# A change to a kernel

A Trainium2 kernel in raw Bass. Each change is traced through the code before it is run; then its result is given, and at the end why.

## The inputs

The reference program's inputs, by name, type and shape:

~~~text
L0_attn_hidden_states: float32 [8, 256, 256]
L0_attn_Wq: float32 [2048, 256]
L0_attn_Wk: float32 [2048, 256]
L0_attn_Wv: float32 [4096, 256]
L0_attn_Wo: float32 [256, 4096]
L0_attn_Wq_conv: float32 [2048, 128, 4]
L0_attn_bq_conv: float32 [2048]
L0_attn_Wk_conv: float32 [2048, 128, 4]
L0_attn_bk_conv: float32 [2048]
L0_attn_Wg: float32 [16, 256]
L0_attn_bg: float32 [16]
L0_attn_Wb: float32 [16, 256]
L0_attn_bb: float32 [16]
L0_ffn_gate_w: float32 [256, 7]
L0_ffn_expert_bias: float32 [7]
L0_ffn_shared_w1: float32 [1, 256, 256]
L0_ffn_shared_w2: float32 [1, 128, 256]
L0_ffn_routed_w1: float32 [7, 256, 256]
L0_ffn_routed_w2: float32 [7, 128, 256]
L1_attn_w_qkv: float32 [768, 256]
L1_attn_w_swiglu: float32 [2048, 256]
L1_attn_w_out: float32 [256, 1024]
L1_ffn_gate_w: float32 [8, 256]
L1_ffn_w1: float32 [8, 176, 256]
L1_ffn_w2: float32 [8, 176, 256]
L1_ffn_w3: float32 [8, 256, 176]
L1_ffn_sw1: float32 [352, 256]
L1_ffn_sw2: float32 [352, 256]
L1_ffn_sw3: float32 [256, 352]
L2_attn_wq: float32 [256, 256]
L2_attn_bq: float32 [256]
L2_attn_wk: float32 [256, 256]
L2_attn_bk: float32 [256]
L2_attn_wv: float32 [256, 256]
L2_attn_bv: float32 [256]
L2_attn_wo: float32 [256, 256]
L2_attn_bo: float32 [256]
L2_ffn_Wsh_up: float32 [2, 256, 128]
L2_ffn_Wsh_down: float32 [2, 128, 256]
L2_ffn_Wrt_up: float32 [16, 256, 128]
L2_ffn_Wrt_down: float32 [16, 128, 256]
L2_ffn_W_router: float32 [256, 16]
L3_attn_Wq: float32 [16, 256]
L3_attn_Wk: float32 [16, 256]
L3_attn_Wog: float32 [256, 256]
L3_attn_Wig: float32 [256, 256]
L3_attn_g_weight: float32 [256]
L3_ffn_W_router: float32 [8, 256]
L3_ffn_W_sgate: float32 [1, 256]
L3_ffn_Ws_gate_up: float32 [256, 1408]
L3_ffn_Ws_down: float32 [704, 256]
L3_ffn_We_gate_up: float32 [8, 256, 352]
L3_ffn_We_down: float32 [8, 176, 256]
~~~

## The kernel

This version passes the check below. Parts that the changes do not touch are left out, as marked.

~~~python
import concourse.bass as bass
from concourse import mybir
from contextlib import ExitStack
F32 = mybir.dt.float32
F32R = mybir.dt.float32r
BF16 = mybir.dt.bfloat16
I32 = mybir.dt.int32
F16 = mybir.dt.float16
ACT = mybir.ActivationFunctionType
ALU = mybir.AluOpType
AX = mybir.AxisListType
P = 128
B, S, D = 8, 256, 256
T = B * S
NT = T // P
KC = D // P
W = 512
NW = T // W
# ... lines 19 to 33 left out
PIECES = 4
# ... lines 35 to 40 left out
NH, HD = 32, 8
# ... lines 42 to 52 left out
        self.J, self.act, self.scale = J, act, scale
        self.cols = 2 * KC * P + D
class Sparse:
    def __init__(self, E, F, J, pre, act, gated, router):
        self.E, self.F, self.J, self.pre, self.act, self.gated, self.router = E, F, J, pre, act, gated, router
# ... lines 58 to 60 left out
        self.hid = F // self.HC
        self.piece = 608 if gated else 512
        self.per = 2 if gated else 1
        self.ecols = self.piece * self.per
        self.base = J * self.cols
        self.width = self.base + E * self.ecols
        self.pieces = J + E * self.per
        self.blocks = (2 * T + E * (P - 1)) // P
        self.steps = NW * J
        self.early = pre * J
        self.late = self.steps - self.early
    def added_in(self, w):
        return max(0, (w + 1) * self.J - self.early)
    def front_of(self, g):
        return max(self.slot_of(GROUP * g + GROUP - 1), self.late + g)
    def slot_of(self, t):
        return max(1 + t // 2, self.added_in(t // (W // P)))
class Stage:
    def __init__(self, kind, name, before, tailed):
        self.kind, self.name = kind, name
# ... lines 81 to 86 stand in the diff
FFNS = {
    'L0': Layer(J=L0_E + 1, act=ACT.Silu, scale=0.5),
    'AFT': Layer(J=L1_DFF // P, act=ACT.Silu, scale=1.0),
}
MOES = {
# ... lines 92 to 105 left out
GROUP = W // P
GROUPS = NT // GROUP
STAGES = ['ffn:L0','attn0','ffn:L0','moe:L1','attn1','ffn:AFT','moe:L1','moe:L2','attn2','moe:L2','moe:L3','attn3','moe:L3']
def build(nc, d, out):
    with ExitStack() as ctx:
# ... lines 111 to 115 left out
        class Region:
            def __init__(self, lo, hi):
                self.hi, self.at = hi, lo
            def put(self, name, shape, dt=F32):
                t = nc.alloc_sbuf_tensor_at(name, shape, dt, offset=self.at)
                self.at += size_of(shape, dt)
                assert self.at <= self.hi, (name, self.at - self.hi)
                return t
# ... lines 124 to 154 left out
        IDX = main.put('IDX', [P, NBP], I32)
        EBI = main.put('EBI', [1, NBP], I32)
        xn0 = main.at
        XN = main.put('XN', [P, NT, D])
        a0, a1 = main.at, nc.sbuf_usable_end
# ... lines 160 to 165 stand in the diff
        sg0 = r.at
        SG = r.put('SG', [112, T], BF16)
        LG = r.put('LG', [P, NT, 16])
        LE = r.put('LE', [P, NT, 16])
        RK = r.put('RK', [P, NT, 16])
        SCW = Region(sg0, r.at).put('SCW', [P, NT, 112])
# ... lines 172 to 179 left out
        r = Region(sc0, a1)
        KEPT = r.put('KEPT', [P, L0_E, NT])
        KW = r.put('KW', [P, L0_E, NT])
        r = Region(xn0, a0)
        GS = r.put('GS', [P, 2, W])
# ... lines 185 to 190 stand in the diff
        MCR = r.put('MCR', [P, 3 * P + 2 * NT + 16 * NT + 16])
        r = Region(xn0, a0)
        SGS = r.put('SGS', [P, 2, W])
        SHH = r.put('SHH', [P, 2, W], F32R)
        SHL = r.put('SHL', [P, 2, W], F32R)
        xn3 = r.at
        XNR = r.put('XNR', [P, GROUP, D])
        MXG = Region(xn3, a0).put('MXG', [P, XGS, D])
        r = Region(a0, a1)
# ... lines 200 to 202 left out
        PRD = Region(r.at, a1).put('PRD', [P, 2, NT, 16])
# ... lines 204 to 215 left out
        MS = r.put('MS', [P, 2, NT])
# ... lines 217 to 231 left out
        LGS = r.put('LGS', [32, 2, 2 * P])
# ... lines 233 to 327 left out
        bank = [ctx.enter_context(nc.psum_tensor(f'bank{i}', [P, W], F32)) for i in range(8)]
# ... lines 329 to 338 left out
        x_done = sem('x_done')
        dve_step = sem('dve_step')
        ln_var, ln_sd, ln_rs = sem('ln_var'), sem('ln_sd'), sem('ln_rs')
        xn_ready, turned, xt_hi, xt_lo = sem('xn_ready'), sem('turned'), sem('xt_hi'), sem('xt_lo')
        logits, lg_sb = sem('logits'), sem('lg_sb')
# ... lines 344 to 355 left out
        up_done, act_done, prod_done, h_done = sem('up_done'), sem('act_done'), sem('prod_done'), sem('h_done')
        hh_done, h_ready, down_done = sem('hh_done'), sem('h_ready'), sem('down_done')
# ... lines 358 to 381 left out
            'gqb', 'gs_done', 'gs_masked', 'at_sb', 'go_done', 'go_kept', 'go_turned', 'go_hi', 'go_lo', 'gg_done', 'gg_sum', 'gg_silu', 'gg_sq'))
        gw_hi = sem('gw_hi')
        gg_gate, os_done = sem('gg_gate'), sem('os_done')
        stages = []
# ... lines 386 to 392 stand in the diff
            if kind == 'ffn':
                pieces += st.f.J
                steps += NW * st.f.J
                gates += NW * st.f.J
                l0 += name == 'L0'
                xd += NW
            if kind == 'moe':
                pieces += st.m.pieces
                steps += st.m.steps
                gates += st.m.steps * st.m.gated
                moe += 1
                added += NW
                blocks += st.m.blocks
                xd += NT
            rt += st.routed
            if name != 'AFT':
                ln += 1
                tr += 1
# ... lines 411 to 430 left out
        def f32(ap):
            return ap.bitcast(F32)
# ... lines 433 to 439 left out
        RING = (6, 7, 4, 5)
        TURN_BANKS = (6, 7, 2, 3)
        HALF = NT // 2
        def tiles_of(g):
            return range(GROUP * g, GROUP * (g + 1)), slice(GROUP * g, GROUP * (g + 1))
        def rows_of(st, t):
            return XNR[:, t % GROUP, :] if st.tailed else XN[:, t, :]
        def banks_of(st):
            return TURN_BANKS if st.routed else RING
# ... lines 449 to 455 stand in the diff
            for t in tiles:
                last = nc.vector.bn_aggr(MV[:, t, :], ST6[:, t, :])
            step(last)
            nc.vector.tensor_scalar(VE[:, part], MV[:, part, 1], LN_EPS, None, ALU.add).then_inc(ln_var, 1)
        def front_root(act, st, g):
            act.wait_ge(ln_var, GROUPS * st.ln + g + 1)
            nc.scalar.activation(SD[:, tiles_of(g)[1]], VE[:, tiles_of(g)[1]], ACT.Sqrt).then_inc(ln_sd, 1)
        def front_deviations(dve, st, g):
            part = tiles_of(g)[1]
            dve.wait_ge(ln_sd, GROUPS * st.ln + g + 1)
            step(nc.vector.reciprocal(RS[:, part], SD[:, part]))
            nc.vector.scalar_tensor_tensor(NB[:, part], MV[:, part, 0], -1.0, RS[:, part], ALU.mult, ALU.mult).then_inc(ln_rs, 1)
        def front_norm(act, st, g):
            act.wait_ge(ln_rs, GROUPS * st.ln + g + 1)
            if st.tailed and g:
                act.wait_ge(turned, st.tr * HALF + 2 * g)
                if st.kind == 'moe':
                    act.wait_ge(xn_out, 16 * (GROUPS * st.moe + g))
            for t in tiles_of(g)[0]:
                nc.scalar.activation(rows_of(st, t), X[:, t, :], ACT.Identity, bias=NB[:, t:t + 1],
                                     scale=RS[:, t:t + 1]).then_inc(xn_ready, 1)
        def front_store(act, st, g):
# ... lines 478 to 495 stand in the diff
                    front_moments(dve, st, g)
                if 1 <= g < GROUPS + 1:
                    front_deviations(dve, st, g - 1)
                if g >= 2 and st.kind != 'attn1':
                    front_low(dve, st, 2 * g - 4)
                    front_low(dve, st, 2 * g - 3)
        def front_scalar(act, st):
            for g in range(GROUPS + 3):
                if g < GROUPS:
                    front_root(act, st, g)
                if 1 <= g < GROUPS + 1:
                    front_norm(act, st, g - 1)
                    if st.kind == 'moe':
                        front_store(act, st, g - 1)
                for p in (2 * g - 4, 2 * g - 3):
                    if 0 <= p < HALF and st.kind != 'attn1':
                        front_high(act, st, p)
                for p in (2 * g - 6, 2 * g - 5):
                    if 0 <= p < HALF and st.routed:
# ... lines 515 to 531 left out
        def turn_pair(o, src, p, slots):
            for k in range(KC):
                for q in range(2):
                    last = nc.tensor.transpose(o[:, (2 * k + q) * P:(2 * k + q + 1) * P],
                                               src[:, (2 * p + q) % slots, k * P:(k + 1) * P], ID)
            last.then_inc(turned, 1)
        def pair_high(act, o, n, p):
            act.wait_ge(turned, n * HALF + p + 1)
            nc.scalar.activation(XTH[:, :, p * 2 * P:(p + 1) * 2 * P], o[:, :].rearrange('p (k t) -> p k t', k=KC),
                                 ACT.Copy).then_inc(xt_hi, 1)
        def pair_low(dve, o, n, p):
            dve.wait_ge(xt_hi, n * HALF + p + 1)
            part = slice(p * 2 * P, (p + 1) * 2 * P)
            nc.vector.tensor_tensor(XTL[:, :, part], o[:, :].rearrange('p (k t) -> p k t', k=KC), f32(XTH[:, :, part]),
                                    ALU.subtract).then_inc(xt_lo, 1)
        def turn_tensor(pe, n, src, ready, before):
            for p in range(HALF):
                pe.wait_ge(ready, before + 2 * p + 2)
                if p >= len(RING):
                    pe.wait_ge(xt_lo, n * HALF + p - len(RING) + 1)
# ... lines 552 to 593 left out
        def scores0_kept(eng, st, half, q):
            eng.wait_ge(l0_turned, 4 * st.l0 + half + 1)
            part = SC[:, (2 * half + q) * W:(2 * half + q + 1) * W]
            if q == 0:
                nc.scalar.activation(part, bank[4][0:112, :], ACT.Copy).then_inc(l0_copied, 1)
# ... lines 599 to 603 left out
        def route0_vector(dve, st):
            dve.wait_ge(r_logits, HALF * (st.rt + 1))
# ... lines 606 to 639 left out
        def keep0_weights(dve, st, product):
# ... lines 641 to 648 left out
            step(nc.vector.tensor_tensor(flat(KEPT), flat(KEPT), total(1), ALU.subtract))
# ... lines 650 to 656 left out
        def at(eng, b, scale, plus):
            return b * scale + plus if isinstance(b, int) else eng.snap(b * scale + plus)
        def up_tensor(pe, st, j, a, tok):
            ff = st.f
            pe.wait_ge(w_ready, st.pieces + j + 1)
            for m in range(2):
                for k in range(KC):
# ... lines 664 to 736 stand in the diff
                w, j = (s, 0) if s < NW else expert_of(s - NW)
                if s >= 2:
                    pe.wait_ge(h_done, st.steps + s - 1)
                up_tensor(pe, st, j, s % 2, w * W).then_inc(up_done, 1)
            def shared_out(w):
# ... lines 742 to 748 stand in the diff
                    pe.wait_ge(shared_done, NW * (st.l0 + 1))
                if i == 1:
                    pe.wait_ge(l0_made, 6 * (st.l0 + 1))
# ... lines 752 to 758 stand in the diff
            up(2)
            scores0_tensor(pe, st, 1)
            up(3)
            for n in range(SEARCH):
# ... lines 763 to 772 left out
            for i in range(EXPERTS):
                if EARLY_UPS + 3 + i < NW + EXPERTS:
                    up(EARLY_UPS + 3 + i)
                down(i)
        def l0_scalar(act, st):
            front_scalar(act, st)
            route0_scalar(act, st)
            def silu(s):
                act.wait_ge(up_done, st.steps + s + 1)
                nc.scalar.activation(GS[:, s % 2, :], bank[s % 2][:, :], ACT.Silu).then_inc(act_done, 1)
            def shared_high(w):
                if w >= 2:
                    act.wait_ge(down_done, st.steps + w - 1)
                act.wait_ge(h_done, st.steps + w + 1)
                nc.scalar.activation(HH[:, w % 2, :], HF[:, w % 2, :], ACT.Copy).then_inc(hh_done, 1)
            def high(i):
                w, j = expert_of(i)
                act.wait_ge(down_done, st.steps + NW + max(i - 2, 0))
                act.wait_ge(h_done, st.steps + NW + i + 1)
                nc.scalar.activation(HH[:, i % 3, :], HID[:, j - 1, w * W:(w + 1) * W], ACT.Copy).then_inc(hh_done, 1)
# ... lines 793 to 815 left out
        def l0_pool(pool, st):
            for i in range(EXPERTS):
                w, j = expert_of(i)
                pool.wait_ge(h_ready, st.steps + NW + i)
                pool.wait_ge(down_done, st.steps + NW + max(i - 2, 0))
                pool.wait_ge(hh_done, st.steps + NW + i + 1)
                nc.gpsimd.tensor_tensor(HL[:, LOW_SLOT[i % 3], :], HID[:, j - 1, w * W:(w + 1) * W], f32(HH[:, i % 3, :]),
                                        ALU.subtract).then_inc(h_ready, 1)
        def l0_vector(dve, st):
            front_vector(dve, st)
            route0_vector(dve, st)
            def product(s):
                w, j = (s, 0) if s < NW else expert_of(s - NW)
                o = HID[:, j - 1, w * W:(w + 1) * W] if j else HF[:, s % 2, :]
                dve.wait_ge(act_done, st.steps + s + 1)
                nc.vector.tensor_tensor(o, GS[:, s % 2, :], bank[2 + s % 2][:, :], ALU.mult).then_inc(h_done, 1)
            def shared_low(w):
                if w >= 2:
                    dve.wait_ge(down_done, st.steps + w - 1)
                dve.wait_ge(hh_done, st.steps + w + 1)
                nc.vector.tensor_tensor(HL[:, LOW_SLOT[w % 2], :], HF[:, w % 2, :], f32(HH[:, w % 2, :]), ALU.subtract).then_inc(h_ready, 1)
            def shared_in(w):
                dve.wait_ge(down_done, st.steps + w + 1)
                add_result(st, w * (W // P)).then_inc(shared_done, 1)
            def added(i):
                w, j = expert_of(i)
                dve.wait_ge(down_done, st.steps + NW + i + 1)
# ... lines 843 to 848 left out
                if j == L0_E:
                    nc.vector.sem_inc(x_done, 1)
# ... lines 851 to 878 left out
                if EARLY_UPS + 3 + i < NW + EXPERTS:
                    product(EARLY_UPS + 3 + i)
        LOGIT, COUNT = 4, 5
        INDEX_COL = 256
# ... lines 883 to 900 stand in the diff
                                        start=True, stop=True)
            last.then_inc(r_logits, 1)
        def logits_high(act, st, p):
# ... lines 904 to 910 stand in the diff
            if w == 0:
                pe.wait_ge(w_ready, st.pieces + j + 1)
            for u in range(m.ups):
                for k in range(KC):
                    col = j * m.cols + (u * KC + k) * P
                    last = mm3(bank[2 * u + s % 2][:, :], (MWH[:, col:col + P], MWL[:, col:col + P]), xt(k, w * W, W),
                               k == 0, k == KC - 1)
            last.then_inc(up_done, 1)
        def shared_down(pe, st, s):
            m = st.m
            w, j = divmod(s, m.J)
            col = j * m.cols + m.cols - D
            pe.wait_ge(h_ready, st.steps + s + 1)
            if j == 0 and st.added + w:
                pe.wait_ge(shared_added, st.added + w)
            for u in range(W // P):
                hid = slice(u * P, (u + 1) * P)
                last = mm3(bank[6 + u // 2][:, (u % 2) * D:(u % 2 + 1) * D],
                           (SHH[:, s % 2, hid], SHL[:, s % 2, hid]), (MWH[:, col:col + D], MWL[:, col:col + D]),
                           j == 0 and u % 2 == 0, j == m.J - 1 and u % 2 == 1)
            last.then_inc(down_done, 1)
        def moe_prefix(pe, st):
            n = st.m.E * NT
            counted = MB[:, 0:st.m.E, :].rearrange('p e t -> p (e t)')
            pe.wait_ge(routed, 4 * st.moe + 2)
            nc.tensor.matmul(bank[COUNT][:, 0:n], TRB[:, 0, :], counted, start=True, stop=True)
            nc.tensor.matmul(bank[COUNT][:, 256:256 + n], TRB[:, 1, :], counted, start=True, stop=True).then_inc(r_prefix, 1)
        def moe_inverse(pe, st, c):
            chunks = 2 * NT // CHUNK
            pe.wait_ge(r_hot, chunks * st.moe + c + 1)
# ... lines 941 to 944 left out
        def moe_tensor(pe, st):
# ... lines 946 to 996 left out
            def down(b, col):
                n = st.blocks + b
                pe.wait_ge(b_hlo, n + 1)
                if b >= 2:
                    pe.wait_ge(b_kept, n - 1)
                for c in range(m.HC):
                    part = bass.ds(col + c * m.piece + (F2 if m.gated else KC * P), D)
                    last = mm3(bank[DOWN_BANK[b % 2]][:, 0:D], (HTH[0:m.hid, b % DEEP, c, :], HTL[0:m.hid, b % DEEP, c, :]),
                               (MWH[0:m.hid, part], MWL[0:m.hid, part]), c == 0, c == m.HC - 1)
                last.then_inc(b_down, 1)
            pe.wait_ge(routed, 4 * st.moe + 3)
# ... lines 1008 to 1020 left out
            nx = st.next
# ... lines 1022 to 1044 left out
        def shared_scalar(act, st, s):
            a = s % 2
            act.wait_ge(up_done, st.steps + s + 1)
            nc.scalar.activation(SGS[:, a, :], bank[a][:, :], st.m.act).then_inc(act_done, 1)
            if st.m.gated:
                act.wait_ge(h_done, st.gates + s + 1)
            else:
                act.wait_ge(act_done, st.steps + s + 1)
            nc.scalar.activation(SHH[:, a, :], SGS[:, a, :], ACT.Copy).then_inc(hh_done, 1)
# ... lines 1054 to 1057 left out
        def pieces_high(act, st, lo, hi):
            for j in range(lo, hi):
                n = st.pieces + j
                at_, cols = piece_of(st.m, j)
                act.wait_ge(raw_in[n % RAW_SLOTS], 16 * (n // RAW_SLOTS + 1))
                nc.scalar.activation(MWH[:, at_:at_ + cols], RAW[:, n % RAW_SLOTS, 0:cols], ACT.Copy).then_inc(w_hi, 1)
        def moe_scalar(act, st):
# ... lines 1065 to 1071 stand in the diff
                nc.scalar.activation(SGT[:, :].unsqueeze(2), bank[LOGIT][:, 0:256].rearrange('p (t e) -> p t e', e=16)[:, :, 8:9], ACT.Sigmoid).then_inc(sg_done, 1)
                act.wait_ge(sg_done, st.moe - 3)
                nc.scalar.activation(SGT[:, :], SGT[:, :], ACT.Copy, scale=0.5)
            nc.scalar.activation(ME[:, :, 0:m.E], ML1[:, :, 0:m.E], ACT.Exp).then_inc(r_exp, 1)
# ... lines 1076 to 1082 stand in the diff
                nc.scalar.activation(GH[:, b % DEEP, :], bank[X_BANK[b % 2]][:, 0:D], ACT.Copy).then_inc(b_xhi, 1)
            def hidden(b):
                n = st.blocks + b
                act.wait_ge(b_up, n + 1)
                if b >= DEEP:
# ... lines 1088 to 1090 left out
            def hidden_high(b):
                n = st.blocks + b
                act.wait_ge(b_hturned, n + 1)
                nc.scalar.activation(HTH[0:m.hid, b % DEEP, 0:m.HC, :],
                                     bank[TURNED_BANK[b % 2]][0:m.hid, 0:m.HC * P].rearrange('p (c t) -> p c t', t=P),
                                     ACT.Copy).then_inc(b_hhi, 1)
# ... lines 1097 to 1105 left out
            nx = st.next
# ... lines 1107 to 1123 left out
        def moe_best(st, which):
# ... lines 1125 to 1128 left out
            first = MS[:, 0, :]
# ... lines 1130 to 1135 left out
        def moe_shift(dve, st):
            E = st.m.E
            lg = bank[LOGIT][:, 0:256].rearrange('p (t e) -> p t e', e=16)[:, :, 0:E]
            dve.wait_ge(r_logits, HALF * (st.rt + 1))
            step(nc.vector.tensor_reduce(MS[:, 0, :], lg, AX.X, ALU.max))
            nc.vector.tensor_tensor(ML1[:, :, 0:E], lg, MS[:, 0, :].unsqueeze(2).to_broadcast([P, NT, E]), ALU.subtract).then_inc(routed, 1)
        def moe_first(dve, st):
            E = st.m.E
            me = ME[:, :, 0:E]
            dve.wait_ge(r_exp, st.moe + 1)
# ... lines 1146 to 1154 left out
        def moe_places(dve, st):
            E = st.m.E
            flat = lambda t: t[:, 0:E, :].rearrange('p e t -> p (e t)')
            before, totals = slots_of(st, 0, E), slots_of(st, 1, E)
            dve.wait_ge(r_prefix, st.moe + 1)
# ... lines 1160 to 1179 left out
        def moe_hot(dve, st, c):
# ... lines 1181 to 1183 left out
            if c >= 2:
                dve.wait_ge(r_hot_read, chunks * st.moe + c - 1)
# ... lines 1186 to 1200 left out
        def moe_index(dve, st):
            dve.wait_ge(r_hot_read, 2 * NT // CHUNK * (st.moe + 1))
            nc.vector.tensor_copy(IDX[:, :], bank[LOGIT][:, INDEX_COL:INDEX_COL + NBP]).then_inc(routed, 1)
        def shared_vector(dve, st, s):
            a = s % 2
            dve.wait_ge(act_done, st.steps + s + 1)
            if st.m.gated:
                nc.vector.tensor_tensor(SGS[:, a, :], SGS[:, a, :], bank[2 + a][:, :], ALU.mult).then_inc(h_done, 1)
            dve.wait_ge(hh_done, st.steps + s + 1)
            nc.vector.tensor_tensor(SHL[:, a, :], SGS[:, a, :], f32(SHH[:, a, :]), ALU.subtract).then_inc(h_ready, 1)
        def shared_add(dve, st, w):
            dve.wait_ge(down_done, st.steps + st.m.J * (w + 1))
# ... lines 1213 to 1223 left out
        def combine(dve, st, t):
# ... lines 1225 to 1235 left out
            last.then_inc(x_done, 1)
        def moe_vector(dve, st):
# ... lines 1238 to 1263 left out
            def low(b):
                n = st.blocks + b
                dve.wait_ge(b_xhi, n + 1)
                nc.vector.tensor_tensor(GL[:, b % DEEP, :], bank[X_BANK[b % 2]][:, 0:D], f32(GH[:, b % DEEP, :]),
                                        ALU.subtract).then_inc(b_xlo, 1)
# ... lines 1269 to 1271 left out
            def hidden_low(b):
                dve.wait_ge(b_hhi, st.blocks + b + 1)
                nc.vector.tensor_tensor(HTL[0:m.hid, b % DEEP, 0:m.HC, :],
                                        bank[TURNED_BANK[b % 2]][0:m.hid, 0:m.HC * P].rearrange('p (c t) -> p c t', t=P),
                                        f32(HTH[0:m.hid, b % DEEP, 0:m.HC, :]), ALU.subtract).then_inc(b_hlo, 1)
# ... lines 1277 to 1291 left out
            nx = st.next
            for k in range(m.front_of(GROUPS - 1) + (3 if nx else 1)):
# ... lines 1294 to 1298 left out
                for g in range(GROUPS if nx else 0):
                    done = m.front_of(g)
                    if k == done + 1:
                        front_deviations(dve, nx, g)
                    if k == done + 2:
                        front_low(dve, nx, 2 * g)
                        front_low(dve, nx, 2 * g + 1)
# ... lines 1306 to 1308 left out
                for g in range(GROUPS if nx else 0):
                    if k == m.front_of(g):
                        front_moments(dve, nx, g)
        def moe_pool(pool, st):
            m = st.m
# ... lines 1314 to 1320 stand in the diff
                nc.gpsimd.tensor_tensor(MWL[:, at_:at_ + cols], RAW[:, n % RAW_SLOTS, 0:cols], f32(MWH[:, at_:at_ + cols]),
                                        ALU.subtract).then_inc(w_ready, 1)
            pool.wait_ge(xn_out, 16 * GROUPS * (st.moe + 1))
            pool.wait_ge(routed, 4 * st.moe + 4)
# ... lines 1325 to 1333 left out
            for t in range(NT):
                if t >= YGS // 2:
                    pool.wait_ge(x_done, st.xd + t - YGS // 2 + 1)
                for c in range(2):
                    i = 2 * (NT * st.moe + t) + c
# ... lines 1339 to 1355 left out
        def decay0_tensor(pe, st):
            pe.wait_ge(xt_lo, (st.tr + 1) * HALF)
# ... lines 1358 to 1365 left out
        def attn0_tensor(pe, st):
            decay0_tensor(pe, st)
            def scores(s, done):
                pe.wait_ge(qk_ready, done * 2 + 2 * (s + 1))
                if not (isinstance(done, int) and done + s == 0):
                    pe.wait_ge(x_done, done + (st.xd + s))
# ... lines 1372 to 1389 left out
            def pair(i):
                first = isinstance(i, int)
# ... lines 1392 to 1435 left out
        def attn0_scalar(act, st):
# ... lines 1437 to 1441 left out
            def scores_hi(s, done):
                act.wait_ge(p_done, done + (s + 1))
                nc.scalar.activation(PH[:, :, :], PF[:, :, :], ACT.Copy).then_inc(p_hi, 1)
            def pair(i):
                first = isinstance(i, int)
                done = at(nc.scalar, i, STEPS, 0)
                heads = at(nc.scalar, i, 2, 0)
                for s in range(STEPS):
                    hh, n = divmod(s, NW)
                    if n == 0:
                        act.wait_ge(m_done, heads + (hh + 1))
                        nc.scalar.activation(MH[:, :, :], bank[4][:, :].rearrange('p (k d) -> p k d', k=KC),
                                             ACT.Copy).then_inc(m_hi, 1)
# ... lines 1455 to 1462 left out
                    for o in range(2):
                        nc.scalar.activation(VH[:, s % 2, 2 * o:2 * o + 2, :],
                                             bank[4 + o][:, :].rearrange('p (t d) -> p t d', t=2), ACT.Copy).then_inc(v_hi, 1)
# ... lines 1466 to 1471 left out
                    nc.scalar.activation(QH[:, :], QG[:, :], ACT.Copy).then_inc(qk_hi, 1)
                    act.wait_ge(ks_done, done + (s + 1))
                    nc.scalar.activation(KH[:, :], KS[:, :], ACT.Copy).then_inc(qk_hi, 1)
                    for q in PIECES_AT[n]:
                        act.wait_ge(raw_in[q], at(nc.scalar, i, 32, 16 * (st.pieces // PIECES + hh + 2)))
                        nc.scalar.activation(HWH[:, 1 - hh, q * PIECE:(q + 1) * PIECE], RAW[:, q, 0:PIECE],
                                             ACT.Copy).then_inc(w_hi, 1)
# ... lines 1479 to 1482 left out
        def attn0_vector(dve, st):
# ... lines 1484 to 1488 left out
            nc.vector.tensor_tensor(WBGL[:, :, :], WBG[:, :, :], f32(WBGH[:, :, :]), ALU.subtract).then_inc(prepared, 1)
# ... lines 1490 to 1495 left out
            def scores_lo(s, done):
                dve.wait_ge(p_hi, done + (s + 1))
                nc.vector.tensor_tensor(PL[:, :, :], PF[:, :, :], f32(PH[:, :, :]), ALU.subtract).then_inc(p_ready, 1)
            def add(s, done):
# ... lines 1500 to 1504 left out
                last.then_inc(x_done, 1)
            def pair(i):
                first = isinstance(i, int)
# ... lines 1508 to 1510 left out
                for s in range(STEPS):
                    hh, n = divmod(s, NW)
                    if n == 0:
                        dve.wait_ge(m_hi, heads + (hh + 1))
                        nc.vector.tensor_tensor(ML[:, :, :], bank[4][:, :].rearrange('p (k d) -> p k d', k=KC),
                                                f32(MH[:, :, :]), ALU.subtract).then_inc(m_ready, 1)
# ... lines 1517 to 1548 left out
        def attn0_pool(pool, st):
            def piece_lo(parity, slot, split):
                part = slice(slot * PIECE, (slot + 1) * PIECE)
                pool.wait_ge(w_hi, split)
                nc.gpsimd.tensor_tensor(HWL[:, parity, part], RAW[:, slot, 0:PIECE], f32(HWH[:, parity, part]),
                                        ALU.subtract).then_inc(w_ready, 1)
            rounds = st.pieces // PIECES
            for q in range(PIECES):
                pool.wait_ge(raw_in[q], 16 * (rounds + 1))
# ... lines 1558 to 1561 left out
            with pool.Fori(0, PAIRS) as i:
                done = nc.gpsimd.snap(i * STEPS)
                for s in range(STEPS):
                    hh, n = divmod(s, NW)
                    for q, (src, hi, lo) in enumerate(((QG, QH, QL), (KS, KH, KL))):
                        pool.wait_ge(qk_hi, done * 2 + (2 * s + q + 1))
                        nc.gpsimd.tensor_tensor(lo[:, :], src[:, :], f32(hi[:, :]), ALU.subtract).then_inc(qk_ready, 1)
# ... lines 1569 to 1703 left out
        def attn2_tensor(pe, st):
            def project(b, c, parts=(0, 1)):
# ... lines 1706 to 1714 left out
                for m in parts:
                    for k in range(KC):
                        col = slice(k * D + c * P, k * D + (c + 1) * P)
# ... lines 1718 to 1720 left out
            def project_values(b, chunks=range(KC)):
# ... lines 1722 to 1724 left out
                for c in chunks:
                    for k in range(KC):
                        col = slice(k * D + c * P, k * D + (c + 1) * P)
# ... lines 1728 to 1897 left out
        def attn2_vector(dve, st):
            def low(b, c):
# ... lines 1900 to 1976 left out
        def attn2_pool(pool, st):
            def put_values(b, c):
# ... lines 1979 to 1982 left out
                for j in range(HPG):
                    col = slice(j * HD, (j + 1) * HD)
# ... lines 1985 to 1996 left out
            def batch(b, prev=True, new=True):
# ... lines 1998 to 2003 left out
                if prev:
# ... lines 2005 to 2007 left out
                    nc.gpsimd.tensor_tensor(x, x, YO[:, :, :], ALU.add).then_inc(x_done, 1)
# ... lines 2009 to 2017 left out
        def attn3_tensor(pe, st):
            pe.wait_ge(xt_lo, (st.tr + 1) * HALF)
# ... lines 2020 to 2070 left out
        def attn3_scalar(act, st):
            for n in range(POOL_PIECES, 10):
                slot = st.pieces + n
                act.wait_ge(raw_in[slot % RAW_SLOTS], 16 * (slot // RAW_SLOTS + 1))
                nc.scalar.activation(GWH[:, n, :], RAW[:, slot % RAW_SLOTS, 0:512], ACT.Copy).then_inc(gw_hi, 1)
# ... lines 2076 to 2080 left out
            for n in range(HALF):
                act.wait_ge(xg_done, n + 1)
                nc.scalar.activation(XG[:, 2 * n:2 * n + 2, :], bank[2 + n % 2][:, :].rearrange('p (t d) -> p t d', t=2),
                                     ACT.Copy).then_inc(xg_kept, 1)
            with act.Fori(0, B // 2) as i:
                two = nc.scalar.snap(i * 2)
                for a in range(2):
                    act.wait_ge(os_done, two + (a + 1))
                    act.wait_ge(go_done, two + (a + 1))
                    nc.scalar.activation(OB[:, a, :, :], bank[a][:, :].rearrange('p (t d) -> p t d', t=2), ACT.Copy).then_inc(go_kept, 1)
                for a in range(2):
                    act.wait_ge(go_turned, two + (a + 1))
                    nc.scalar.activation(GTH[:, a, :, :], bank[2 + a][:, :].rearrange('p (c t) -> p c t', c=KC), ACT.Copy).then_inc(go_hi, 1)
# ... lines 2094 to 2103 left out
        def attn3_vector(dve, st):
            dve.wait_ge(w_ready, st.pieces + POOL_PIECES)
            for n in range(POOL_PIECES, 10):
                dve.wait_ge(gw_hi, n - POOL_PIECES + 1)
                nc.vector.tensor_tensor(GWL[:, n, :], RAW[:, (st.pieces + n) % RAW_SLOTS, 0:512], f32(GWH[:, n, :]),
                                        ALU.subtract).then_inc(w_ready, 1)
# ... lines 2110 to 2137 left out
            with dve.Fori(0, B // 2) as i:
                two = nc.vector.snap(i * 2)
                for a in range(2):
                    nc.vector.tensor_copy(AT[:, a, :].rearrange('p (n t) -> p n t', t=GC).unsqueeze(2),
                                          ATA[:, :, bass.ds(nc.vector.snap(i * 2 + a), 1), :]).then_inc(at_sb, 1)
                for a in range(2):
                    dve.wait_ge(go_hi, two + (a + 1))
                    nc.vector.tensor_tensor(GTL[:, a, :, :], bank[2 + a][:, :].rearrange('p (c t) -> p c t', c=KC), f32(GTH[:, a, :, :]),
                                            ALU.subtract).then_inc(go_lo, 1)
                for a in range(2):
                    dve.wait_ge(gg_done, two + (a + 1))
                    nc.vector.tensor_tensor(GS2[:, a, :, :], bank[4 + a][:, :].rearrange('p (t d) -> p t d', t=2),
                                            XG[:, bass.ds(nc.vector.snap(i * 4 + 2 * a), 2), :], ALU.add).then_inc(gg_sum, 1)
# ... lines 2151 to 2163 left out
            for t in range(NT):
                nc.vector.scalar_tensor_tensor(X[:, t, :], OS[:, t, :], RS[:, t:t + 1], X[:, t, :], ALU.mult, ALU.add).then_inc(x_done, 1)
# ... lines 2166 to 2177 left out
        def _(sp):
# ... lines 2179 to 2186 left out
            for st in stages:
# ... lines 2188 to 2191 left out
                if st.kind.startswith('attn') and st.xd:
                    sp.wait_ge(x_done, st.xd)
# ... lines 2194 to 2204 left out
            for g in range(GROUPS):
                sp.wait_ge(x_done, xd - NT + GROUP * (g + 1))
                sp.dma_start(out[g * W:(g + 1) * W, :].rearrange('(t p) d -> p t d', p=P), X[:, tiles_of(g)[1], :]).then_inc(st_out, 16)
            sp.wait_ge(st_out, 16 * GROUPS)
        def split_pieces(pool, st, count, cols, hi, lo):
            for j in range(count):
# ... lines 2211 to 2215 left out
                nc.gpsimd.tensor_tensor(lo(j), slot, f32(hi(j)), ALU.subtract).then_inc(w_ready, 1)
        @block.gpsimd
        def _(pool):
            for st in stages:
                if st.xd:
                    pool.wait_ge(x_done, st.xd)
# ... lines 2222 to 2240 left out
        def _(pe):
            pe.wait_ge(ld_c, 112)
            for st in stages:
                if st.name == 'L0':
                    l0_tensor(pe, st)
                if st.name == 'AFT':
                    aft_tensor(pe, st)
                if st.kind == 'moe':
                    moe_tensor(pe, st)
                if st.kind in ('attn0', 'attn2', 'attn3') and not st.tailed:
# ... lines 2251 to 2255 left out
                if st.kind == 'attn2':
                    attn2_tensor(pe, st)
                if st.kind == 'attn3':
                    attn3_tensor(pe, st)
        @block.scalar
        def _(act):
            for st in stages:
# ... lines 2263 to 2269 stand in the diff
                    front_scalar(act, st)
                if st.kind == 'attn0':
                    attn0_scalar(act, st)
                if st.kind == 'attn1':
                    attn1_scalar(act, st)
                if st.kind == 'attn2':
# ... lines 2276 to 2279 left out
        def _(dve):
# ... lines 2281 to 2296 left out
            nc.vector.tensor_tensor(RWS[:, :, :, 16:32], RWR[:, :, :, :], f32(RWS[:, :, :, 0:16]), ALU.subtract).then_inc(consts, 1)
            dve.wait_ge(ld_x, 16)
            for st in stages:
                if st.xd:
                    dve.wait_ge(x_done, st.xd)
# ... lines 2302 to 2413 left out
~~~

## The check

Each version is built for the chip and then run in the instruction-level simulator with its race detector on. The run must end, and the outputs must be finite and agree with the reference within bounds. A version can fail by a data race, a semaphore race, a deadlock, NaN or inf, wrong values, a read of memory that it has not written, or a refusal by the build. The simulator fills memory that was never written with NaN and refuses most reads of bytes that still belong to an earlier tile.

## Change 1, to the kernel above

~~~diff
--- before.py
+++ after.py
@@ -81,6 +81,8 @@
         self.f = FFNS[name] if kind == 'ffn' else None
         self.m = MOES[name] if kind == 'moe' else None
         self.tailed, self.next = tailed, None
+        self.beside = tailed == 'AFT'
+        self.per = GROUP if tailed == 'moe' else 1
         self.routed = kind == 'moe' or name == 'L0'
         self.router = self.m.router if self.m else 0
         (self.pieces, self.steps, self.ln, self.tr, self.l0, self.moe, self.rt, self.added, self.blocks, self.xd, self.gates) = before
@@ -160,6 +162,7 @@
         r = Region(a0, a1)
         WH = r.put('WH', [P, FFNW], F32R)
         WL = r.put('WL', [P, FFNW], F32R)
+        hid0 = r.at
         HID = r.put('HID', [P, L0_E, T])
         sc0 = r.at
         SC = r.put('SC', [112, T])
@@ -185,6 +188,7 @@
         HH = r.put('HH', [P, 3, W], F32R)
         HL = r.put('HL', [P, 3, W], F32R)
         HF = Region(xn0 + 4 * W * 4, a0).put('HF', [P, 2, W])
+        HLA = Region(hid0, a1).put('HLA', [P, 2, W], F32R)
         LOW_SLOT = (1, 2, 0)
         r = Region(xn0, a0)
         RWR = r.put('RWR', [P, 4, KC, 16])
@@ -386,7 +390,11 @@
         pieces = steps = ln = tr = l0 = moe = rt = added = blocks = xd = gates = 0
         for s in STAGES:
             kind, _, name = s.partition(':')
-            tailed = len(stages) and stages[-1].kind == 'moe' and kind in ('moe', 'attn2')
+            tailed = None
+            if len(stages) and stages[-1].kind == 'moe' and kind in ('moe', 'attn2'):
+                tailed = 'moe'
+            if len(stages) and stages[-1].name == 'AFT':
+                tailed = 'AFT'
             st = Stage(kind, name, (pieces, steps, ln, tr, l0, moe, rt, added, blocks, xd, gates), tailed)
             if tailed:
                 stages[-1].next = st
@@ -449,7 +457,7 @@
         def front_moments(dve, st, g):
             tiles, part = tiles_of(g)
             if st.tailed:
-                dve.wait_ge(x_done, st.xd - NT + GROUP * (g + 1))
+                dve.wait_ge(x_done, st.xd - st.per * (GROUPS - g - 1))
             for t in tiles:
                 last = nc.vector.bn_stats(ST6[:, t, :], X[:, t, :])
             step(last)
@@ -478,18 +486,21 @@
             act.wait_ge(xn_ready, st.ln * NT + GROUP * (g + 1))
             rows = XNR[:, :, :] if st.tailed else XN[:, tiles_of(g)[1], :]
             nc.scalar.dma_start(dxn[g * W:(g + 1) * W, :].rearrange('(t p) d -> p t d', p=P), rows).then_inc(xn_out, 16)
+        def front_bank(st, p):
+            if st.beside and p < HALF - 2:
+                return bank[5]
+            return bank[banks_of(st)[p % len(RING)]]
         def front_turn(pe, st, p):
-            banks = banks_of(st)
             pe.wait_ge(xn_ready, st.ln * NT + 2 * p + 2)
-            if p >= len(banks):
-                pe.wait_ge(xt_lo, st.tr * HALF + p - len(banks) + 1)
-            turn_pair(bank[banks[p % len(banks)]], XNR if st.tailed else XN, p, GROUP if st.tailed else NT)
+            if st.beside and 1 <= p < HALF - 2:
+                pe.wait_ge(xt_lo, st.tr * HALF + p)
+            elif not st.beside and p >= len(RING):
+                pe.wait_ge(xt_lo, st.tr * HALF + p - len(RING) + 1)
+            turn_pair(front_bank(st, p), XNR if st.tailed else XN, p, GROUP if st.tailed else NT)
         def front_high(act, st, p):
-            banks = banks_of(st)
-            pair_high(act, bank[banks[p % len(banks)]], st.tr, p)
+            pair_high(act, front_bank(st, p), st.tr, p)
         def front_low(dve, st, p):
-            banks = banks_of(st)
-            pair_low(dve, bank[banks[p % len(banks)]], st.tr, p)
+            pair_low(dve, front_bank(st, p), st.tr, p)
         def front_vector(dve, st):
             for g in range(GROUPS + 2):
                 if g < GROUPS:
@@ -664,73 +675,118 @@
                     col = j * ff.cols + (m * KC + k) * P
                     last = mm3(bank[2 * m + a][:, :], (WH[:, col:col + P], WL[:, col:col + P]), xt(k, tok, W), k == 0, k == KC - 1)
             return last
-        def down_tensor(st, j, a, first, final, low=6):
+        def down_tensor(st, j, hl, first, final, low=6):
             col = j * st.f.cols + st.f.cols - D
             for u in range(W // P):
                 hid = slice(u * P, (u + 1) * P)
                 last = mm3(bank[low + u // 2][:, (u % 2) * D:(u % 2 + 1) * D],
-                           (HH[:, a, hid], HL[:, LOW_SLOT[a], hid]), (WH[:, col:col + D], WL[:, col:col + D]),
+                           (hl[0][:, hid], hl[1][:, hid]), (WH[:, col:col + D], WL[:, col:col + D]),
                            first and u % 2 == 0, final and u % 2 == 1)
             last.then_inc(down_done, 1)
-        def round_tensor(pe, st, i):
-            ff = st.f
-            before = at(nc.tensor, i, ff.J, st.steps)
-            for j in range(ff.J):
-                up_tensor(pe, st, j, j % 2, at(nc.tensor, i, W, 0)).then_inc(up_done, 1)
-                if j:
-                    pe.wait_ge(h_ready, before + j)
-                    down_tensor(st, j - 1, (j - 1) % 2, j == 1, False)
-                elif not isinstance(i, int):
-                    last_down(pe, st, before)
-        def last_down(pe, st, count):
-            pe.wait_ge(h_ready, count)
-            down_tensor(st, st.f.J - 1, (st.f.J - 1) % 2, False, True)
-        def round_scalar(act, st, i):
-            ff = st.f
-            before = at(nc.scalar, i, ff.J, st.steps)
-            for j in range(ff.J):
-                act.wait_ge(up_done, before + (j + 1))
-                nc.scalar.activation(GS[:, j % 2, :], bank[j % 2][:, :], ff.act).then_inc(act_done, 1)
-                if j >= 2:
-                    act.wait_ge(down_done, before + (j - 1))
-                act.wait_ge(h_done, before + (j + 1))
-                nc.scalar.activation(HH[:, j % 2, :], HF[:, j % 2, :], ACT.Copy).then_inc(hh_done, 1)
-        def round_vector(dve, st, i):
-            ff = st.f
-            before = at(nc.vector, i, ff.J, st.steps)
-            for j in range(ff.J):
-                a = j % 2
-                dve.wait_ge(act_done, before + (j + 1))
-                nc.vector.tensor_tensor(HF[:, a, :], GS[:, a, :], bank[2 + a][:, :], ALU.mult).then_inc(h_done, 1)
-                if j == 0 and not isinstance(i, int):
-                    dve.wait_ge(down_done, before)
-                    add_result(st, nc.vector.snap(i * (W // P) - W // P)).then_inc(x_done, 1)
-                if j >= 2:
-                    dve.wait_ge(down_done, before + (j - 1))
-                dve.wait_ge(hh_done, before + (j + 1))
-                nc.vector.tensor_tensor(HL[:, LOW_SLOT[a], :], HF[:, a, :], f32(HH[:, a, :]), ALU.subtract).then_inc(h_ready, 1)
+        def aft_tensor(pe, st):
+            ff, nx = st.f, st.next
+            pe.wait_ge(xt_lo, st.tr * HALF)
+            def down(n):
+                j = n % ff.J
+                pe.wait_ge(h_ready, st.steps + n + 1)
+                if j == 0 and n:
+                    pe.wait_ge(x_done, st.xd + n // ff.J)
+                down_tensor(st, j, (HH[:, n % 2, :], HLA[:, n % 2, :]), j == 0, j == ff.J - 1)
+            for n in range(NW * ff.J):
+                w, j = divmod(n, ff.J)
+                if n >= 2:
+                    pe.wait_ge(h_done, st.gates + n - 1)
+                up_tensor(pe, st, j, n % 2, w * W).then_inc(up_done, 1)
+                if n:
+                    down(n - 1)
+                if w and j == 2:
+                    front_turn(pe, nx, 2 * w - 2)
+                if w and j == 3:
+                    front_turn(pe, nx, 2 * w - 1)
+                if w and j == 4:
+                    moe_logits(pe, nx, 2 * w - 2)
+                if w and j == 5:
+                    moe_logits(pe, nx, 2 * w - 1)
+                if w and j == 6:
+                    logits_sum(pe, nx, 2 * w - 2)
+                if w and j == 7:
+                    logits_sum(pe, nx, 2 * w - 1)
+            down(NW * ff.J - 1)
+            for p in (HALF - 2, HALF - 1):
+                front_turn(pe, nx, p)
+            for p in (HALF - 2, HALF - 1):
+                moe_logits(pe, nx, p)
+            for p in (HALF - 2, HALF - 1):
+                logits_sum(pe, nx, p)
+        def aft_scalar(act, st):
+            ff, nx = st.f, st.next
+            for n in range(NW * ff.J):
+                w, j = divmod(n, ff.J)
+                act.wait_ge(up_done, st.steps + n + 1)
+                nc.scalar.activation(GS[:, n % 2, :], bank[n % 2][:, :], ff.act).then_inc(act_done, 1)
+                if n >= 2:
+                    act.wait_ge(down_done, st.steps + n - 1)
+                act.wait_ge(h_done, st.gates + n + 1)
+                nc.scalar.activation(HH[:, n % 2, :], HF[:, n % 2, :], ACT.Copy).then_inc(hh_done, 1)
+                if w and j == 0:
+                    front_root(act, nx, w - 1)
+                if w and j == 1:
+                    front_norm(act, nx, w - 1)
+                    front_store(act, nx, w - 1)
+                if w and j == 2:
+                    front_high(act, nx, 2 * w - 2)
+                if w and j == 3:
+                    front_high(act, nx, 2 * w - 1)
+                if w and j == 4:
+                    logits_high(act, nx, 2 * w - 2)
+                if w and j == 5:
+                    logits_high(act, nx, 2 * w - 1)
+            front_root(act, nx, GROUPS - 1)
+            front_norm(act, nx, GROUPS - 1)
+            front_store(act, nx, GROUPS - 1)
+            for p in (HALF - 2, HALF - 1):
+                front_high(act, nx, p)
+            for p in (HALF - 2, HALF - 1):
+                logits_high(act, nx, p)
+        def aft_vector(dve, st):
+            ff, nx = st.f, st.next
+            for n in range(NW * ff.J):
+                w, j = divmod(n, ff.J)
+                dve.wait_ge(act_done, st.steps + n + 1)
+                nc.vector.tensor_tensor(HF[:, n % 2, :], GS[:, n % 2, :], bank[2 + n % 2][:, :], ALU.mult).then_inc(h_done, 1)
+                if w and j == 0:
+                    dve.wait_ge(down_done, st.steps + n)
+                    add_result(st, w * (W // P) - W // P).then_inc(x_done, 1)
+                if n >= 2:
+                    dve.wait_ge(down_done, st.steps + n - 1)
+                dve.wait_ge(hh_done, st.steps + n + 1)
+                nc.vector.tensor_tensor(HLA[:, n % 2, :], HF[:, n % 2, :], f32(HH[:, n % 2, :]), ALU.subtract).then_inc(h_ready, 1)
+                if w and j == 0:
+                    front_moments(dve, nx, w - 1)
+                if w and j == 1:
+                    front_deviations(dve, nx, w - 1)
+                if w and j == 2:
+                    front_low(dve, nx, 2 * w - 2)
+                if w and j == 3:
+                    front_low(dve, nx, 2 * w - 1)
+            dve.wait_ge(down_done, st.steps + NW * ff.J)
+            add_result(st, T // P - W // P).then_inc(x_done, 1)
+            front_moments(dve, nx, GROUPS - 1)
+            front_deviations(dve, nx, GROUPS - 1)
+            front_low(dve, nx, HALF - 2)
+            front_low(dve, nx, HALF - 1)
         def add_result(st, tile, low=6):
             for q in range(2):
                 x = X[:, bass.ds(tile + 2 * q, 2), :]
                 last = nc.vector.scalar_tensor_tensor(x, bank[low + q][:, :].rearrange('p (t d) -> p t d', t=2),
                                                       st.f.scale, x, ALU.mult, ALU.add)
             return last
-        def rounds(eng, one_round, st):
-            one_round(eng, st, 0)
-            with eng.Fori(1, NW) as i:
-                one_round(eng, st, i)
-        def aft_tensor(pe, st):
-            pe.wait_ge(xt_lo, st.tr * HALF)
-            rounds(pe, round_tensor, st)
-            last_down(pe, st, st.steps + NW * st.f.J)
-        def aft_vector(dve, st):
-            rounds(dve, round_vector, st)
-            dve.wait_ge(down_done, st.steps + NW * st.f.J)
-            add_result(st, T // P - W // P).then_inc(x_done, 1)
         SEARCH = len(SHIFTS)
         PAIR_BANKS = (6, 4)
         def expert_of(x):
             return x // L0_E, 1 + x % L0_E
+        def l0_parts(a):
+            return HH[:, a, :], HL[:, LOW_SLOT[a], :]
         def l0_tensor(pe, st):
             front_tensor(pe, st)
             def up(s):
@@ -742,7 +798,7 @@
                 pe.wait_ge(h_ready, st.steps + w + 1)
                 if w:
                     pe.wait_ge(shared_done, NW * st.l0 + w)
-                down_tensor(st, 0, w % 2, True, True)
+                down_tensor(st, 0, l0_parts(w % 2), True, True)
             def down(i):
                 w, j = expert_of(i)
                 if i == 0:
@@ -752,7 +808,7 @@
                 if i >= 2:
                     pe.wait_ge(prod_done, EXPERTS * st.l0 + i - 1)
                 pe.wait_ge(h_ready, st.steps + NW + i + 1)
-                down_tensor(st, j, i % 3, True, True, PAIR_BANKS[i % 2])
+                down_tensor(st, j, l0_parts(i % 3), True, True, PAIR_BANKS[i % 2])
             up(0)
             up(1)
             scores0_tensor(pe, st, 0)
@@ -883,18 +939,24 @@
         X_BANK, UP_BANK, TURNED_BANK, DOWN_BANK = (2, 4), (0, 1), (3, 6), (5, 7)
         def slots_of(st, e_major, E):
             return bank[COUNT][:, e_major * 256:e_major * 256 + E * NT].rearrange('p (e t) -> p e t', t=NT)
+        def logits_bank(st, p):
+            if st.beside and p < HALF - 2:
+                return bank[LOGIT][0:32, 2 * P:4 * P]
+            return bank[p % 2][0:32, 0:2 * P]
         def moe_logits(pe, st, p):
             pe.wait_ge(xt_lo, st.tr * HALF + p + 1)
-            if p >= 2:
+            if st.beside and 1 <= p < HALF - 2:
+                pe.wait_ge(lg_sb, HALF * st.rt + p)
+            elif p >= 2:
                 pe.wait_ge(lg_sb, HALF * st.rt + p - 1)
-            o = bank[p % 2][0:32, 0:2 * P]
+            o = logits_bank(st, p)
             for k in range(KC):
                 x = slice(p * 2 * P, (p + 1) * 2 * P)
                 nc.tensor.matmul(o, RWS[:, st.router, k, 0:32], XTH[:, k, x], start=k == 0, stop=False)
                 last = nc.tensor.matmul(o, RWS[:, st.router, k, 32:64], XTL[:, k, x], start=False, stop=k == KC - 1)
             last.then_inc(logits, 1)
         def logits_sum(pe, st, p):
-            pe.wait_ge(lg_sb, HALF * st.rt + p + 1)
+            pe.wait_ge(lg_sb, HALF * st.rt + (p | 1 if st.beside else p) + 1)
             for q in range(2):
                 t = 2 * p + q
                 last = nc.tensor.matmul(bank[LOGIT][:, t * 16:(t + 1) * 16], LGS[:, p % 2, q * P:(q + 1) * P], HALVES[:, :],
@@ -904,7 +966,7 @@
             act.wait_ge(logits, HALF * st.rt + p + 1)
             if p >= 2:
                 act.wait_ge(r_logits, HALF * st.rt + p - 1)
-            nc.scalar.activation(LGS[:, p % 2, :], bank[p % 2][0:32, 0:2 * P], ACT.Copy).then_inc(lg_sb, 1)
+            nc.scalar.activation(LGS[:, p % 2, :], logits_bank(st, p), ACT.Copy).then_inc(lg_sb, 1)
         def shared_up(pe, st, s):
             m = st.m
             w, j = divmod(s, m.J)
@@ -1065,7 +1127,7 @@
             m = st.m
             if not st.tailed:
                 front_scalar(act, st)
-            if st.tailed:
+            if st.tailed == 'moe':
                 pieces_high(act, st, 0, min(m.J, 4))
             act.wait_ge(routed, 4 * st.moe + 1)
             if m.E + 1 == 9 and st.name == 'L3':
@@ -1076,7 +1138,7 @@
             act.wait_ge(xn_out, 16 * GROUPS * (st.moe + 1))
             for s in range(m.early):
                 shared_scalar(act, st, s)
-                if st.tailed:
+                if st.tailed == 'moe':
                     pieces_high(act, st, pieces_by(m, s), pieces_by(m, s + 1))
             def high(b):
                 act.wait_ge(b_turned, st.blocks + b + 1)
@@ -1314,7 +1376,7 @@
             for j in range(m.pieces):
                 n = st.pieces + j
                 at_, cols = piece_of(m, j)
-                if not st.tailed:
+                if st.tailed != 'moe':
                     pool.wait_ge(raw_in[n % RAW_SLOTS], 16 * (n // RAW_SLOTS + 1))
                     nc.gpsimd.tensor_copy(MWH[:, at_:at_ + cols], RAW[:, n % RAW_SLOTS, 0:cols]).then_inc(w_hi, 1)
                 pool.wait_ge(w_hi, n + 1)
@@ -2263,7 +2325,7 @@
                 if st.name == 'L0':
                     l0_scalar(act, st)
                 if st.name == 'AFT':
-                    rounds(act, round_scalar, st)
+                    aft_scalar(act, st)
                 if st.kind == 'moe':
                     moe_scalar(act, st)
                 if st.kind.startswith('attn') and not st.tailed:
~~~

### Trace

1. The diff, in order.
 - Stage gets `beside` and `per`.
 - `hid0` and `HLA` [P,2,W] F32R are placed over HID.
 - `tailed` becomes None, 'moe' or 'AFT', and the stage after AFT (moe:L1) is tied to it.
 - `front_moments` uses `st.per` in its x_done wait.
 - `front_bank` sends pairs 0 to 5 to bank 5.
 - `down_tensor` takes operands. The Fori rounds become the unrolled `aft_tensor`, `aft_scalar` and `aft_vector`, which interleave the next stage's front; `h_done` is based on `st.gates`.
 - `l0_parts` is added.
 - `logits_bank` uses bank 4 columns 256:512; `moe_logits`, `logits_sum` and `logits_high` follow it.
 - `pieces_high` and the pool copy test `tailed` against 'moe'.

2. Stage constants. T=2048, NT=16, NW=4, GROUP=4, GROUPS=4, HALF=8. For a moe tail the wait is xd-4*(3-g), equal to the old xd-16+4(g+1). For the AFT tail nx.xd is AFT's xd+4, so g=0 waits for xd+1 and g=3 for xd+4. `add_result` increments x_done once per window, so the counts agree. AFT adds nothing to ln, tr, rt or moe, so nx.ln and nx.tr equal AFT's own.

3. Does `h_done` on `st.gates` break a count? ffn stages add NW*J to gates, and a moe stage adds its steps only when gated, which matches the increments in `product` and `shared_vector`. The removed code used `st.steps`; since the base passes, the two totals agree at AFT. This closes.

4. SBUF under XN, in bytes from xn0. GS is 0 to 4096, HH slots 0 and 1 are 4096 to 8192, HF is 8192 to 12288. SGS, SHH and SHL fill 12288, so XNR is 12288 to 16384. HL starts at 10240, and slots 1 and 2 would be exactly XNR; moving the low parts to HLA avoids that. HH slot 2 would meet HF but AFT uses only `n % 2`.

5. HLA bytes. It is written by DVE before each `h_ready`, then read by `down`. It lies past WH and WL, inside HID, which belongs to L0. Could attn1 or the next moe's weights be there? DVE enters a stage after `dve.wait_ge(x_done, st.xd)`, and the pool enters the moe after `pool.wait_ge(x_done, st.xd)`, reached only after the last `down_done`. The offsets of LGS and the statistics buffers are left out, so an alias with HLA or WH cannot be formed from the printed lines.

6. AFT pipeline reuse. Up n writes banks n%2 and 2+n%2 after h_done gates+n-1, so product n-2 has finished, and silu before it by `act_done`. HH and HLA slots wait for down_done n-1, which is down n-2. GS is free because ACT waited `h_done` for n-2; HF because DVE waited `hh_done` for n-2, which covers ACT's copy, and `act_done` for n, which through `up_done` and the `h_ready` wait of down n-2 covers DVE's own subtract. Last trip: `down(NW*ff.J - 1)` needs the last h_ready. Banks 6 and 7: at n=J DVE waits for J downs, adds and sets x_done to xd+1; PE's down(J) waits for that value. No overlap.

7. Do the interleaved waits cycle? For w=1:
 - j=0: DVE sets ln_var; ACT takes the root.
 - j=1: DVE signals h_ready, then ln_rs; ACT normalises groups 0's four tiles and stores.
 - j=2: PE does down(J+1), then turns pair 0; ACT copies high, DVE low.
 - j=3: PE's down(J+2) needs h_ready, issued before that `front_low`; pair 1 then waits for xt_lo tr*8+1, already on its way.
 - j=4: `moe_logits(0)`; ACT copies it.
 - j=5: `moe_logits(1)` waits for lg_sb base+1; ACT copies.
 - j=6 and 7: the sums wait for base+2.
 Each wait points to work earlier on another queue. ACT's copy for p=2 needs r_logits base+1, from the window before. J must be at least 8; L1_DFF is left out.

8. XTH and XTL are rewritten while AFT runs. At w, pairs 2w-2 and 2w-1 cover tokens 512(w-1) to 512w, window w-1. ACT writes them after up_done for n=wJ+2, when every up of window w-1 has completed; DVE follows through xt_hi. The later ups read window w or later. The final pairs run after all ups.

9. Bank 5: pair p waits for xt_lo tr*8+p, so pair p-1 has been read by ACT and then DVE. Pairs 6 and 7 go to TURN_BANKS entries 2 and 3, that is banks 2 and 3, whose last products were covered by the final h_ready. Nothing of AFT uses 4 or 5.

10. Bank 4 is shared by partial logits and sums. The Trainium skill's PSUM page says `first_mm` clears has_written bits over the bank and quadrants but not data, and that a PE write concurrent with another engine's access to one bank and quadrant collides. Could `logits_sum(0)` write while ACT copies pair 1? `p | 1` makes it wait for base+2, after both copies. `moe_logits(2)` waits for base+2 too. Each moe_logits group of four matmuls is issued without another bank-4 matmul between, so a sum's start clears no open group. Sums fill columns 0:256 and keep earlier tiles.

11. Tail. `moe_logits(6)` uses bank 0 and (7) bank 1; silu is finished. Pair 6 waits for lg_sb base+5, pair 7 for base+6; sum 6 waits for base+8. Thus shared_up later finds banks 0 to 3 read. `moe_shift` waits for r_logits 8*(rt+1), all eight sums.

12. XNR reuse: group g waits for turned tr*8+2g and xn_out 16*(4*moe+g), so both turns and the store of the previous group have ended. Only one store is outstanding, so the DMA count is unambiguous.

13. Engine duties. For the AFT tail the pool still copies MWH, as it did when this stage was untailed, and ACT skips `pieces_high`; w_hi gets one increment per piece. ACT skips `front_scalar`. The matching tests in moe_tensor and moe_vector are left out; they already serve a truthy tail.

14. Operands: `hl[0][:, hid]` slices an access pattern, and HLA is F32R like HL. l0_parts gives the old slots.

15. Forecast: no printed line yields a fault. The riskiest access is the bank 4 sum beside ACT's copy, closed by `p | 1 if st.beside else p`. Left-out offsets and tail tests remain as risk; a pass is expected.

Verdict before the run: it passes the check (chance of passing: 80 in 100).

### Result

The version passed the check. It also gave the right result on a Trainium2 chip.

## Why change 1 passed

A near version failed with a data race:

~~~text
PsumBankConflict: PSUM bank conflict (core 0): PE WRITE(bank4) and the earlier Activation READ(bank4) both use PSUM bank 4, partitions 0-31, and nothing orders them: the earlier instruction is Activation instruction #1264 and engine PE is only synchronized with Activation instructions through #1263.
Prior Instruction I-28569 : ACT Activation wait:S[logits]>=26 out=[dt.float32@LGS_144_set+256:[[512, 32], [1, 256]]] in=[dt.float32@bank4_set+256:[[512, 32], [1, 256]], 0, 1, 0] func=ActivationFunctionType.Copy  update:S[lg_sb]++1
[cut]
~~~

From that version to this one:

~~~diff
--- before.py
+++ after.py
@@ -957,5 +957,5 @@
             last.then_inc(logits, 1)
         def logits_sum(pe, st, p):
-            pe.wait_ge(lg_sb, HALF * st.rt + p + 1)
+            pe.wait_ge(lg_sb, HALF * st.rt + (p | 1 if st.beside else p) + 1)
             for q in range(2):
                 t = 2 * p + q
~~~

The tightest place is bank 4, which now holds both the partial logits of pairs 0 to 5 (`bank[LOGIT][0:32, 2 * P:4 * P]`) and the sums in columns 0:256. In window 1, PE issues `moe_logits` for pairs 0 and 1 and then `logits_sum` for pair 0, while ACT may still be copying pair 1 out. Columns differ, but bank and partitions 0-31 are the same.

`(p | 1 if st.beside else p) + 1` makes the sum of pair 0 wait for base+2, that is for both copies. With `p + 1` it waited for base+1 only.

The near run's message fits: `S[logits]>=26` is 8*3+1+1, pair 1 of the moe stage after AFT, read from `bank4_set+256` into LGS slot 1. PE knew ACT only through #1263, likely the HH copy at j=5, reached through `h_ready` of `down(n - 1)`. The PE write is not named; `logits_sum(0)` is likely.

The rule, in the message and the Trainium skill's PSUM page, is that two engines must be ordered by bank and quadrant, not by address. In the kernel before the change the same `p + 1` was safe, because `o = bank[p % 2][0:32, 0:2 * P]` kept the partials out of bank 4.

The trace in hindsight. The forecast was right. Step 10 decided it: it asked whether `logits_sum(0)` could write while ACT copies pair 1, and closed it with `p | 1` and base+2. The near run shows the conflict when that line is missing.



Step 5 left open HLA against buffers with unprinted offsets, step 7 left open whether J is at least 8, and step 13 assumed that the left-out tests in moe_tensor and moe_vector serve the new tail. The passing run found no fault from any of the three in the simulator, and the right result came from the chip as well; the lines themselves stay unprinted.

To carry over. When partial results move into a PSUM bank that another matmul also writes, check that each such write waits for every pending read of that bank and quadrant, including the next pair's, even where the columns are disjoint.
